# A change to a kernel

A Trainium2 kernel in raw Bass. Each change is traced through the code before it is run; then its result is given, and at the end why.

## The inputs

From the reference program:

~~~python
kernel_name = 'mk_conv_attn_hybrid_d4_conv_nhwc768_r4_392624'
~~~

The reference program's inputs, by name, type and shape:

~~~text
x: float32 [8, 32, 32, 192]
L0_conv_Wqkv: float32 [192, 576]
L0_conv_bqkv: float32 [576]
L0_conv_Wproj: float32 [192, 192]
L0_conv_bproj: float32 [192]
L0_conv_rel_pos_h: float32 [64, 16]
L0_conv_rel_pos_w: float32 [64, 16]
L1_conv_qkv_w: float32 [144, 48]
L1_conv_proj_w: float32 [192, 192]
L1_conv_proj_b: float32 [192]
L2_attn_w_qkv: float32 [192, 576]
L2_attn_w_proj: float32 [192, 192]
L2_attn_b_proj: float32 [192]
L2_ffn_Wd: float32 [16, 192]
L2_ffn_Wg: float32 [4, 16]
L2_ffn_We: float32 [4, 16, 16]
L2_ffn_be: float32 [4, 16]
L2_ffn_Wu: float32 [192, 16]
L2_ffn_gamma: float32 [192]
L3_attn_Wq: float32 [192, 192]
L3_attn_Wk: float32 [192, 192]
L3_attn_Wv: float32 [192, 192]
L3_attn_Wp: float32 [192, 192]
L3_attn_bp: float32 [192]
L3_attn_tvk: float32 [30, 16]
L3_attn_thk: float32 [30, 16]
L3_attn_tvv: float32 [30, 16]
L3_attn_thv: float32 [30, 16]
L3_ffn_gate_w: float32 [192, 6]
L3_ffn_gate_b: float32 [6]
L3_ffn_w1: float32 [6, 192, 768]
L3_ffn_b1: float32 [6, 768]
L3_ffn_w2: float32 [6, 768, 192]
L3_ffn_b2: float32 [6, 192]
~~~

## The kernel

This version passes the check below. Parts that the changes do not touch are left out, as marked.

~~~python
from contextlib import ExitStack
import numpy as np
import concourse.bass as bass
from concourse import mybir
F32 = mybir.dt.float32
BF16 = mybir.dt.bfloat16
ALU = mybir.AluOpType
ACT = mybir.ActivationFunctionType
AX = mybir.AxisListType.X
B, HW, C = 8, 1024, 192
NH, D = 12, 16
P = 128
T = HW // P
G, CG = 2, 96
HEADS = B * NH
# ... lines 16 to 24 left out
    def sb(self, name, shape, dt=F32):
        return self.ctx.enter_context(self.nc.sbuf_tensor(f"{self.name}_{name}", shape, dt))
    def ps(self, name, shape, dt=F32):
        return self.ctx.enter_context(self.nc.psum_tensor(f"{self.name}_{name}", shape, dt))
    def sem(self, name):
        self.sems.append(self.nc.alloc_semaphore(name=f"{self.name}_{name}"))
        return self.sems[-1]
# ... lines 32 to 42 left out
    def __init__(self, st, kind, eps, X, ident, gavg, J, bank, filled, emptied, rows=CG, early=False):
        self.early = early
        self.kind, self.eps, self.X, self.ident, self.gavg = kind, eps, X, ident, gavg
        self.J, self.bank, self.filled, self.emptied = J, bank, filled, emptied
# ... lines 47 to 54 left out
        self.s_passed = st.sem("norm_wait_passed")
# ... lines 56 to 125 left out
        def step(ins, n):
            ins.then_inc(self.s_chain, 1)
            dve.wait_ge(self.s_chain, CH * b + n)
# ... lines 129 to 169 left out
        rows = [st.sb(f"rows{i}", [P, 4, 3 * C]) for i in range(2)]
        s_w = st.sem("weights_loaded")
        s_ones = st.sem("ones_ready")
        s_st = [st.sem(f"rows{i}_stored") for i in range(2)]
# ... lines 174 to 245 left out
    rows = 3 * w
# ... lines 247 to 280 left out
def relative_terms(nc, kind, scr, w):
    W = (32, 32) if kind == "L0" else (33, 31)
    EXT = (63, 63) if kind == "L0" else (65 + 33, 61 + 31)
    NI = 2
# ... lines 285 to 288 left out
    J, NB, NU = len(jobs), 8, 2
    with Stage(nc, f"{kind}R") as st:
# ... lines 291 to 304 left out
            def load(u, gr):
                for g in range(G):
                    for i in range(NI):
                        sp.dma_start(qT[u][:, g * NI + i, :],
                                     scr["q"][bass.ds((gr * NI + i) * NH + 6 * g, 6), :, :].rearrange("h r n -> (h r) n")).then_inc(s_q[u], 16)
            def store(gr):
                for h in range(2):
                    for ax in range(2):
                        sp.wait_ge(emptied[0], J // 2 * gr + (ends[h, ax] + 2) // 2)
                        sp.wait_ge(emptied[1], J // 2 * gr + (ends[h, ax] + 1) // 2)
                        for g in range(G):
                            for i in range(NI):
                                sp.dma_start(scr[f"rel{ax}"][gr * 4 * NI + 4 * i + 2 * g + h, 0:3 * W[ax], :],
                                             stage[ax][:, g * NI + i, :]).then_inc(s_out[ax], 16)
# ... lines 319 to 348 left out
        def empty(eng, which):
            with eng.Fori(0, B // NI // NU) as i:
                for u in range(NU):
                    gr = i * NU + u
                    for n, (h, ax, j, _, _, pieces) in enumerate(jobs):
# ... lines 354 to 359 left out
                        for k, (col, cnt, runs, tok0, step, far) in enumerate(pieces):
# ... lines 361 to 368 left out
                            ins = nc.scalar.copy(d, s) if which == 0 else nc.vector.tensor_copy(d, s)
                        ins.then_inc(emptied[which], 1)
        def turned(buf, tok0, step, cnt, runs):
            first = tok0 - tok0 % step if kind == "L0" else 1
# ... lines 373 to 380 left out
def project_heads(nc, kind, X, VH, scr, cst, w):
# ... lines 382 to 384 left out
    NB = 6
    with Stage(nc, f"{kind}A") as st:
# ... lines 387 to 389 left out
        def bank(n):
# ... lines 391 to 402 left out
        first = st.sb("first", [CG, 2])
# ... lines 404 to 412 left out
        def _(sp):
            def load(dst, src):
                sp.dma_start(dst, src).then_inc(s_w, 16)
                nw[0] += 16
# ... lines 417 to 429 left out
            def store(b):
                for n, dst, src in ((NK, scr["q"], qT), (NV, scr["k"], kT)):
                    if kind == "L3" and n == NV:
                        sp.wait_ge(s_first, b + 1)
                    else:
                        sp.wait_ge(emptied[0], J // 2 * b + n // 2)
                        sp.wait_ge(emptied[1], J // 2 * b + n // 2)
                    sp.sem_inc(s_sp, 1)
                    for g in range(G):
                        sp.dma_start(dst[bass.ds(b * NH + 6 * g, 6), :, :].rearrange("h r n -> (h r) n"),
                                     src[:, g, :]).then_inc(s_qk_out, 16)
# ... lines 441 to 488 left out
        def empty(eng, which, b, last):
            def copy(dst, src):
                return nc.scalar.copy(dst, src) if which == 0 else nc.vector.tensor_copy(dst, src)
            if kind == "L0":
                eng.wait_ge(s_rows[which], 16 * (b + 1))
                eng.wait_ge(filled, J * b)
                copy(qs[which][:, :, :].rearrange("p t (j d) -> p j t d", j=NH), qk[which][:, :, :, :]).then_inc(s_tok[which], 1)
            for n in range(NQ + which, J, 2):
# ... lines 497 to 515 left out
                else:
                    t = n - NV
                    copy(VH[:, bass.ds(b * NH, NH), t, :], bank(n)[:, 0:C].rearrange("p (h d) -> p h d", h=NH)).then_inc(emptied[which], 1)
# ... lines 519 to 542 left out
        def _(dve):
            dve.wait_ge(s_w, nw[0])
            def image(b, last):
                if kind == "L3":
                    norm.dve(nc, dve, b)
                empty(dve, 1, b, last)
            if kind == "L3":
                norm.dve_stats(nc, dve, 0)
                norm.dve_tok(nc, dve, 0)
# ... lines 552 to 591 stand in the diff
        s_mx = st.sem("max_taken")
        s_mt = st.sem("max_transposed")
        s_mc = st.sem("max_copied")
        s_mo = st.sem("max_stored")
        s_spw = st.sem("sync_wait_passed")
# ... lines 597 to 608 stand in the diff
        def pos(eng, s, v):
            if not isinstance(v, int) or v > 0:
                eng.wait_ge(s, v)
        def groups(eng, steps):
            for u in range(NU):
                steps(u, u, 0)
            with eng.Fori(1, LAST) as i:
                for u in range(NU):
                    steps(i * NU + u, u, i)
            for u in range(NU):
                steps(LAST * NU + u, u, LAST)
        def ahead(H, u, i, n):
# ... lines 621 to 844 stand in the diff
        s_done = st.sem("image_reordered")
        @block.sync
        def _(sp):
            for b in range(B):
# ... lines 849 to 852 left out
def project_out(nc, name, X, source, Wp, bp, cst):
    with Stage(nc, name) as st:
        J, NB = 4 + T, 6
# ... lines 856 to 864 left out
        s_tr = [st.sem("transposed_scalar"), st.sem("transposed_vector")]
# ... lines 866 to 870 left out
        def _(sp):
            sp.dma_start(wp[:, :, :], Wp.rearrange("(k c) n -> c k n", k=G)).then_inc(s_w, 16)
            sp.dma_start(bias[:, :], bp.broadcast_to([P, C])).then_inc(s_w, 16)
            if dram:
                def load(b, u):
                    sp.dma_start(a[u][:, :, :],
                                 source[1][b, :, :].rearrange("(t p) c -> p t c", p=P)).then_inc(s_a[u], 16)
# ... lines 878 to 890 left out
        def _(pe):
            pe.wait_ge(s_w, 32)
            with pe.Fori(0, B // 2) as i:
                for u in range(2):
# ... lines 895 to 897 left out
                    for n in range(4):
                        k, half = n // 2, n % 2
# ... lines 900 to 902 left out
                            mm = nc.tensor.transpose(ring[0:CG, n, q * P:(q + 1) * P], src, cst["ident"][:, :])
                        mm.then_inc(filled, 1)
                    for t in range(T):
                        n = 4 + t
                        pe.wait_ge(s_tr[0], 2 * (b + 1))
                        pe.wait_ge(s_tr[1], 2 * (b + 1))
# ... lines 909 to 915 left out
        def _(act):
            with act.Fori(0, B // 2) as i:
                for u in range(2):
# ... lines 919 to 923 left out
                    for n in (0, 2):
                        act.wait_ge(filled, J * b + n + 1)
                        nc.scalar.copy(aT[:, n // 2, 0:512], ring[0:CG, n, :]).then_inc(s_tr[0], 1)
        @block.vector
        def _(dve):
            with dve.Fori(0, B) as b:
                for n in (1, 3):
                    dve.wait_ge(filled, J * b + n + 1)
                    nc.vector.tensor_copy(aT[:, n // 2, 512:HW], ring[0:CG, n, :]).then_inc(s_tr[1], 1)
# ... lines 933 to 937 left out
def project_dilated(nc, X, planes, cst, Wqkv):
    MT = 3
    J, NB = 4 + 2 * MT * 2, 6
    with Stage(nc, "L1A") as st:
# ... lines 942 to 944 left out
        def bank(n):
# ... lines 946 to 950 left out
        s_st = st.sem("planes_stored")
# ... lines 952 to 989 left out
def attend_dilated(nc, planes, y, cst):
    SETS, KK, PL = 3, 9, 8
# ... lines 992 to 994 left out
    with Stage(nc, "L1B") as st:
        raw = [st.sb(f"raw{c}", [P, HW]) for c in range(3)]
# ... lines 997 to 1006 left out
        planesum = st.sb("planesum", [P, PL])
        spread = st.sb("spread", [KK * PL, KK, P])
# ... lines 1009 to 1012 left out
        s_c = st.sem("constants_loaded")
        s_z = st.sem("borders_zeroed")
        s_ld = [st.sem(f"set{i}_loaded") for i in range(SETS)]
# ... lines 1016 to 1019 left out
        s_exp = st.sem("probs_ready")
# ... lines 1021 to 1030 left out
        def pos(eng, s, v):
            if not isinstance(v, int) or v > 0:
                eng.wait_ge(s, v)
# ... lines 1034 to 1047 left out
            def load(n, i):
                for c in range(3):
                    sp.dma_start(raw[c][:, :], planes[bass.ds(n * 384 + c * P, P), :]).then_inc(s_ld[i], 16)
# ... lines 1051 to 1079 left out
        def _(pe):
            pe.wait_ge(s_c, 32)
            def scores(U, hf, nb):
                if nb == 0:
                    pos(pe, s_sub, U - 1)
                pe.wait_ge(s_prod, 9 * U + nb + 1)
                for t in range(4):
                    c = t * KK * PL + nb * PL
                    mm = nc.tensor.matmul(SC[:, hf, c:c + PL], prod[(hf + nb) % 2][:, t, :], planesum[:, :],
                                          start=True, stop=True)
                mm.then_inc(s_sc, 1)
# ... lines 1091 to 1095 left out
                    mm = nc.tensor.matmul(YT[:, hf, t * P:(t + 1) * P], av[(hf + nb) % 2][:, t, :], cst["ident"][:, :],
                                          start=(nb == 0 and t == 0), stop=(nb == KK - 1 and t == 3), skip_group_check=True)
# ... lines 1098 to 1100 left out
            def steps(g, n0, last):
                for i in range(SETS):
                    for hf in range(2):
                        U = 2 * (n0 + i) + hf
# ... lines 1105 to 1124 left out
        def _(act):
# ... lines 1126 to 1138 left out
            def steps(g, n0, last):
                for i in range(SETS):
                    n = n0 + i
                    for hf in range(2):
                        U = 2 * n + hf
# ... lines 1144 to 1163 left out
                def step(ins, k):
                    ins.then_inc(s_ch, 1)
                    dve.wait_ge(s_ch, 3 * V + k)
# ... lines 1167 to 1207 left out
        own = st.sb("own_mask", [CG, CG])
# ... lines 1209 to 1299 left out
                            mm = nc.tensor.transpose(TR[:, q, :], k3[:, t * P:(t + 1) * P], cst["ident"][0:CG, 0:CG])
# ... lines 1301 to 1404 left out
        ps = st.ps("ps", [CG, 2, NC_, 512])
        K2T, V, VT, KVT, A = (st.sb(n, [CG, NGRP, CG]) for n in ("K2T", "V", "VT", "KVT", "A"))
        eyes = st.sb("eyes", [CG, 3, CG])
        own = st.sb("own", [CG, CG])
        den = st.sb("den", [CG, NGRP])
# ... lines 1410 to 1429 left out
                    mm = nc.tensor.transpose(ps[:, 0, c, g * CG:(g + 1) * CG], K2[:, c * GC + g, :], cst["ident"][0:CG, 0:CG])
# ... lines 1431 to 1517 left out
        s_mx = st.sem("max_taken")
        s_sub = st.sem("shifted")
        s_exp = st.sem("probs_ready")
        s_sm = st.sem("sums_taken")
        s_k1 = st.sem("kernel1_ready")
        s_tr = [st.sem("copied_scalar"), st.sem("copied_vector")]
# ... lines 1524 to 1606 left out
    R, NE, J = 16, 4, 4
# ... lines 1608 to 1618 left out
        rank, routed = st.sb("rank", [P, NE]), st.sb("routed", [P, T])
# ... lines 1620 to 1661 left out
                    mm = nc.tensor.transpose(HT[0:RP, t // 4, t % 4 * P:(t % 4 + 1) * P], hs[:, t, :], cst["ident"][:, :])
# ... lines 1663 to 1671 left out
                    mm = nc.tensor.transpose(HT[0:RP, t // 4, t % 4 * P:(t % 4 + 1) * P], full[:, t, :], cst["ident"][:, :])
# ... lines 1673 to 1709 left out
                def step(ins, n):
                    ins.then_inc(s_ch, 1)
                    dve.wait_ge(s_ch, 9 * b + n)
# ... lines 1713 to 1751 left out
def relative_outputs(nc, X, VH, scr, cst, w):
    W = (33, 31)
    TR = 4
    M = 3 * D
    J = TR * 12 + T
    NB = 8
# ... lines 1758 to 1769 left out
        PR = st.sb("sums", [P, NH, T, 64])
        PI = st.sb("sums_by_triple", [P, TR, T, 64 * 3])
        vs = st.sb("pv", [P, T, C])
        ST = [[st.sb(f"sumsT{a}{i}", [3 * W[a], HW]) for i in range(2)] for a in range(2)]
        oT = st.sb("oT", [M, TR, HW])
        s_w = st.sem("weights_loaded")
        s_ld = st.sem("sums_loaded")
# ... lines 1777 to 1779 left out
        s_pew = st.sem("tensor_wait_passed")
# ... lines 1781 to 1889 left out
def experts(nc, X, cst, w):
    NE, F = 6, 768
# ... lines 1892 to 1895 left out
    with Stage(nc, "L3F") as st:
# ... lines 1897 to 1907 left out
        rank = st.sb("rank", [P, NE])
# ... lines 1909 to 1963 left out
                        mm = nc.tensor.transpose(GTp[0:NE, q * P:(q + 1) * P], Gt[:, 4 * f + q, :], cst["ident"][:, :])
# ... lines 1965 to 1980 left out
        def _(act):
            act.wait_ge(s_w, 112)
            norm.act_std(nc, act, 0)
            def image(b, last):
                norm.act(nc, act, b)
                act.wait_ge(s_d, b + 1)
                nc.scalar.activation(e_[:, :], e_[:, :], ACT.Exp).then_inc(s_e, 1)
# ... lines 1988 to 2004 left out
        def _(dve):
# ... lines 2006 to 2009 left out
            def image(b, last):
                STEPS = 15
                def step(ins, n):
                    ins.then_inc(s_ch, 1)
                    dve.wait_ge(s_ch, STEPS * b + n)
# ... lines 2015 to 2027 left out
                V.tensor_tensor(e_[:, :], m2[:, :], m1[:, :], ALU.subtract).then_inc(s_d, 1)
# ... lines 2029 to 2033 left out
                V.tensor_tensor(oh2[:, :, :], oh2[:, :, :], e_[:, :].to_broadcast([P, T, NE]), ALU.mult).then_inc(s_G, 1)
# ... lines 2035 to 2040 left out
                for e in range(-1, NE):
# ... lines 2042 to 2045 left out
                    for t in range(T):
# ... lines 2047 to 2051 left out
                        else:
                            dve.wait_ge(s_acc, OJ * b + o - T + 1)
                            V.scalar_tensor_tensor(out=xt, in0=OUT[:, o % 2, 0:C], scalar=Gt[:, t, e:e + 1], in1=xt,
                                                   op0=ALU.mult, op1=ALU.add).then_inc(s_acc, 1)
            with dve.Fori(0, B - 1) as b:
                image(b, False)
            image(B - 1, True)
INPUTS = {}
def build(nc, w, out):
    with ExitStack() as ctx:
        X = ctx.enter_context(nc.sbuf_tensor("X", [P, B * T, C], F32))
# ... lines 2063 to 2069 stand in the diff
        with nc.Block() as block:
            @block.sync
            def _(sp):
                for b in range(B):
                    sp.dma_start(X[:, b * T:(b + 1) * T, :],
                                 w["x"][b, :, :].rearrange("(t p) c -> p t c", p=P)).then_inc(s_in, 16)
                sp.dma_start(ident[:, :], w["ident"]).then_inc(s_in, 16)
                sp.dma_start(gavg[:, :], w["gavg"]).then_inc(s_in, 16)
                sp.wait_ge(s_in, 16 * (B + 2))
        def dram(name, shape):
            return nc.dram_tensor(name, shape, F32, kind="Internal").ap()
        def part(prefix):
            return {k[len(prefix):]: v for k, v in w.items() if k.startswith(prefix)}
# ... lines 2083 to 2088 stand in the diff
        with nc.sbuf_tensor("VH0", [P, HEADS, T, D], F32) as VH:
            project_flat(nc, X, scr["flat"], cst, w["L0_Wqkv"])
            project_heads(nc, "L0", X, VH, scr, cst, part("L0_"))
            relative_terms(nc, "L0", scr, part("L0_"))
            attend(nc, "L0", VH, scr, cst)
# ... lines 2094 to 2108 left out
        with nc.sbuf_tensor("VH3", [P, HEADS, T, D], F32) as VH:
# ... lines 2110 to 2119 left out
                                 X[:, b * T:(b + 1) * T, :]).then_inc(s_out, 16)
                sp.wait_ge(s_out, 16 * B)
def constants():
    c = {"ident": np.eye(P, dtype=np.float32)}
    g = np.arange(CG) // 6
# ... lines 2125 to 2136 stand in the diff
    c["tailL3"] = np.ascontiguousarray(np.concatenate([cols, own]).astype(np.float32).T.reshape(T, P, 48).transpose(1, 0, 2))
    g = np.zeros((2, 64, 81), np.float32)
    for h in range(2):
        g[h, np.arange(16), np.arange(16)] = 1
        g[h, 16:47, 16] = 1
# ... lines 2142 to 2149 left out
    row = np.arange(72)[:, None, None]
    c["spread"] = (row == np.arange(9)[None, :, None] * 8 + ch[None, None, :]).astype(np.float32)
    hd = np.arange(CG) // LM
    same = (hd[:, None] == hd[None, :]).astype(np.float32)
    c["block1"], c["block64"], c["blockneg"] = same, same / (HW // LM), (1 - same) * np.float32(-1e30)
    c["eyes"] = np.stack([k * np.eye(CG, dtype=np.float32) for k in (7, 15, 13)], 1)
    c["rank"] = np.tile(np.arange(6, 0, -1, dtype=np.float32), (P, 1))
# ... lines 2157 to 2162 stand in the diff
    o = np.zeros((width, 3, own + 1, 3, D), np.float32)
    for h in range(3):
        o[:, h, :, h] = rows[idx]
    return o.reshape(width * 3, own + 1, 3 * D)
def head_table(rows):
# ... lines 2168 to 2225 left out
~~~

## The check

Each version is built for the chip and then run in the instruction-level simulator with its race detector on. The run must end, and the outputs must be finite and agree with the reference within bounds. A version can fail by a data race, a semaphore race, a deadlock, NaN or inf, wrong values, a read of memory that it has not written, or a refusal by the build. The simulator fills memory that was never written with NaN and refuses most reads of bytes that still belong to an earlier tile.

## Change 1, to the kernel above

~~~diff
--- before.py
+++ after.py
@@ -552,40 +552,41 @@
             with dve.Fori(0, B - 1) as b:
                 image(b, False)
             image(B - 1, True)
-QROW, KROW, MROW = 64, 80, 96
+NBUF = 6
 def attend(nc, kind, VH, scr, cst):
-    W = (32, 32) if kind == "L0" else (33, 31)
-    CT = 32 if kind == "L0" else 64
-    NC = P // CT
-    TW = 17 if kind == "L0" else 81
-    NU = 3
-    HQ = 512
+    L0 = kind == "L0"
+    W = (32, 32) if L0 else (33, 31)
+    OWN = (16, 0) if L0 else (0, 16)
+    CT = 32 if L0 else 64
+    TW = 34 if L0 else 81
+    NU, HQ, NPT, NR = NBUF, 512, 6, 3
+    UNITS = 1 if L0 else 2
+    QH, MH = 3 * D, 3 * D + 1
+    HALF = (0, 64)
     with Stage(nc, f"{kind}B") as st:
-        RAW = st.sb("raw", [96, HW])
-        REST = st.sb("rest", [96, HW])
-        QS = [st.sb(f"QS{u}", [97, 3, HW], BF16) for u in range(NU)]
-        KS = [st.sb(f"KS{u}", [97, 2, HW], BF16) for u in range(NU)]
-        VA = [st.sb(f"VA{u}", [P, T, CT]) for u in range(NU)]
-        PT = [st.sb(f"PT{f}", [P, T, HQ]) for f in range(2)]
-        nmax = st.sb("nmax", [P, T])
-        rden = st.sb("rden", [P, 2, 4])
-        SW = D if kind == "L0" else 64
-        ON = [st.sb(f"ON{f}", [P, 4, SW]) for f in range(2)]
+        RAW = [st.sb(f"raw{i}", [P, HW]) for i in range(2)]
+        KQ = [st.sb(f"kq{i}", [P, 2, P]) for i in range(2)]
+        PK = [st.sb(f"kq_parts{i}", [P, 5, P], BF16) for i in range(2)]
+        QS = [st.sb(f"QS{u}", [P, 4, HW], BF16) for u in range(NU)]
+        KS = [st.sb(f"KS{u}", [P, 2, HQ], BF16) for u in range(NU)]
+        VA = [st.sb(f"VA{i}", [P, T, CT]) for i in range(3)]
+        PT = st.sb("PT", [P, NPT, 2, HQ])
+        nmax = st.sb("nmax", [P, 2, T])
+        rden = st.sb("rden", [P, 2, 8])
+        ON = [st.sb(f"ON{f}", [P, 8, D] if L0 else [P, 4, 64]) for f in range(2)]
         OT = [st.sb(f"OT{f}", [P, HQ]) for f in range(2)]
         gather = st.sb("gather", [P, TW])
-        ST = st.ps("ST", [P, 3, HQ])
-        M = st.ps("M", [P, 2, HQ])
+        MR = st.sb("max_rows", [T, P], BF16)
+        R = st.ps("R", [P, 2 * NR, HQ])
         O = st.ps("O", [P, 2, 512])
-        MT = st.ps("MT", [T, P])
-        MR = st.sb("max_rows", [T, P], BF16)
         s_c = st.sem("constants_loaded")
-        s_z = st.sem("zeroed")
-        s_oh = st.sem("onehot_copied")
+        s_one = st.sem("ones_set")
+        s_oh = st.sem("marks_copied")
         s_ld = st.sem("head_loaded")
-        s_part = st.sem("pool_step")
-        s_split = st.sem("parts_ready")
-        s_kd = st.sem("key_parts_moved")
-        s_qd = st.sem("query_parts_doubled")
+        s_kq = st.sem("key_query_part_step")
+        s_tq = st.sem("query_side_part_step")
+        s_pks = st.sem("key_query_parts_stored")
+        s_kd = st.sem("key_query_parts_placed")
         s_va = st.sem("values_ready")
         s_passed = st.sem("pool_wait_passed")
         s_mf = st.sem("max_scores_filled")
@@ -597,12 +598,12 @@
         s_mr = st.sem("max_row_ready")
         s_st = st.sem("scores_ready")
         s_exp = st.sem("probs_ready")
-        s_pv = st.sem("half_summed")
+        s_pv = st.sem("batch_summed")
         s_ot = st.sem("sums_copied")
         s_tr = st.sem("sums_transposed")
         s_pew = st.sem("tensor_wait_passed")
         s_dn = st.sem("reciprocal_ready")
-        s_on = st.sem("half_normalised")
+        s_on = st.sem("unit_normalised")
         s_po = [st.sem(f"sums_stored{f}") for f in range(2)]
         LAST = HEADS // NU - 1
         block = st.block()
@@ -621,224 +622,307 @@
             if isinstance(H, int) and H + n >= HEADS:
                 return None
             return H + n, (u + n) % NU, i + (u + n) // NU
+        def score_pair(u, j):
+            p = (u + 2 * j) % NR
+            return R[:, 2 * p:2 * p + 2, :]
+        def max_pair(u, j):
+            p = (u + 2 * j + 1) % NR
+            return R[:, 2 * p:2 * p + 2, :]
+        def max_tile(H, u, i, j):
+            nxt = ahead(H, u, i, 1 if j < 2 else 2)
+            return None if nxt is None else nxt + ((j + 6) % T,)
+        def batch_slots(b):
+            return [(2 * b + s, b, s) if L0 else (2 * b + s, 2 * (b % 2) + s, b // 2) for s in range(2)]
         @block.sync
         def _(sp):
-            sp.dma_start(RAW[0:64, :], cst[f"onehot{kind}"]).then_inc(s_c, 16)
+            sp.dma_start(RAW[0][:, 0:HQ], cst[f"marks{kind}"]).then_inc(s_c, 16)
             sp.dma_start(gather[:, :], cst[f"gather{kind}"]).then_inc(s_c, 16)
-            for u in range(NU):
+            for u in range(3):
                 sp.dma_start(VA[u][:, :, D:CT], cst[f"tail{kind}"]).then_inc(s_c, 16)
             sp.wait_ge(s_oh, 1)
             def load(H, u, i):
-                sp.dma_start(RAW[0:W[0], :], scr["rel0"][i, u:3 * W[0]:3, :]).then_inc(s_ld, 16)
-                sp.dma_start(RAW[W[0]:64, :], scr["rel1"][i, u:3 * W[1]:3, :]).then_inc(s_ld, 16)
-                sp.dma_start(RAW[QROW:QROW + D, :], scr["q"][H, :, :]).then_inc(s_ld, 16)
-                sp.dma_start(RAW[KROW:KROW + D, :], scr["k"][H, :, :]).then_inc(s_ld, 16)
+                pos(sp, s_kq, 4 * (H - 1))
+                sp.sem_inc(s_spw, 1)
+                pos(sp, s_tq, 4 * (H - 1))
+                sp.sem_inc(s_spw, 1)
+                raw, kq, h3 = RAW[u % 2], KQ[u % 2], u % 3
+                sp.dma_start(kq[:, 0, :], scr["k"][H, :, :].rearrange("d (c n) -> (d c) n", n=P)).then_inc(s_ld, 16)
+                sp.dma_start(kq[:, 1, :], scr["q"][H, :, :].rearrange("d (c n) -> (d c) n", n=P)).then_inc(s_ld, 16)
+                i3 = i * (NU // 3) + u // 3
+                for h in range(2):
+                    own = 3 * OWN[h] + h3
+                    sp.dma_start(raw[HALF[h]:HALF[h] + W[1], :], scr["rel1"][i3, h3:3 * W[1]:3, :]).then_inc(s_ld, 16)
+                    sp.dma_start(raw[HALF[h] + W[1]:HALF[h] + QH, :], scr["rel0"][i3, own:own + 3 * (QH - W[1] - 1) + 1:3, :]).then_inc(s_ld, 16)
+                    sp.dma_start(raw[HALF[h] + QH:HALF[h] + 64, :], scr["q"][H, :, :]).then_inc(s_ld, 16)
+            def store_parts(H, u):
+                sp.wait_ge(s_kq, 4 * (H + 1))
+                sp.sem_inc(s_spw, 1)
+                pos(sp, s_kd, 96 * (H - NU + 1))
+                sp.sem_inc(s_spw, 1)
+                parts, pk = scr["parts"][u, :, :, :].rearrange("b d (c n) -> (d c) b n", n=P), PK[u % 2]
+                sp.dma_start(parts[:, 3:6, :], pk[:, 0:5:2, :]).then_inc(s_pks, 16)
+                sp.dma_start(parts[:, 1:3, :], pk[:, 1:4:2, :]).then_inc(s_pks, 16)
+                sp.dma_start(parts[:, 0:7:6, :], pk[:, 1:3, :]).then_inc(s_pks, 16)
             def place(H, u):
-                sp.wait_ge(s_split, H + 1)
-                for p in range(2):
-                    sp.dma_start(KS[u][QROW:QROW + D, p, :], QS[u][KROW:KROW + D, 0, :]).then_inc(s_kd, 16)
-                sp.dma_start(KS[u][KROW:KROW + D, :, :], QS[u][KROW:KROW + D, 1:3, :]).then_inc(s_kd, 16)
-                sp.wait_ge(s_kd, 48 * (H + 1))
-                sp.dma_start(QS[u][KROW:KROW + D, 0:2, :], QS[u][QROW:QROW + D, 0:2, :]).then_inc(s_qd, 16)
-                sp.dma_start(QS[u][KROW:KROW + D, 2, :], QS[u][QROW:QROW + D, 0, :]).then_inc(s_qd, 16)
+                sp.wait_ge(s_pks, 48 * (H + 1))
+                sp.sem_inc(s_spw, 1)
+                pos(sp, s_st, 8 * (H - NU + 1))
+                sp.sem_inc(s_spw, 1)
+                parts = scr["parts"][u, :, :, :].rearrange("b d n -> (b d) n")
+                for h in range(2):
+                    keys = slice(HQ * h, HQ * h + HQ)
+                    sp.dma_start(KS[u][HALF[h] + QH:HALF[h] + 64, 0, :], parts[3 * D:4 * D, keys]).then_inc(s_kd, 16)
+                    sp.dma_start(KS[u][HALF[h]:HALF[h] + QH, 1, :], parts[4 * D:7 * D, keys]).then_inc(s_kd, 16)
+                    sp.dma_start(QS[u][HALF[h]:HALF[h] + QH, 3, :], parts[0:3 * D, :]).then_inc(s_kd, 16)
             def row(H, u):
                 sp.wait_ge(s_mc, H + 1)
                 sp.sem_inc(s_spw, 1)
-                pos(sp, s_st, 16 * (H - 2))
+                pos(sp, s_mr, 32 * H)
                 sp.sem_inc(s_spw, 1)
                 sp.dma_start(scr["max"].rearrange("o (t n) -> (o t) n", t=T), MR[:, :]).then_inc(s_mo, 16)
                 sp.wait_ge(s_mo, 16 * (H + 1))
                 sp.sem_inc(s_spw, 1)
-                sp.dma_start(QS[u][MROW:MROW + 1, 0, :], scr["max"]).then_inc(s_mr, 16)
-                sp.sem_inc(s_spw, 1)
+                for h in range(2):
+                    sp.dma_start(QS[u][HALF[h] + QH:HALF[h] + MH, 3, :], scr["max"]).then_inc(s_mr, 16)
+            def store_sums(H, u):
+                for f in range(UNITS):
+                    sp.wait_ge(s_on, UNITS * H + f + 1)
+                    sp.sem_inc(s_spw, 1)
+                    o = u % 2 if L0 else f
+                    rows = scr[f"sums{kind}"][H, :, :] if L0 else scr[f"sums{kind}"][H, HQ * f:HQ * f + HQ, :]
+                    sp.dma_start(rows.rearrange("(q p) d -> p q d", p=P), ON[o][:, :, :]).then_inc(s_po[o], 16)
             load(0, 0, 0)
-            place(0, 0)
             load(1, 1, 0)
-            place(1, 1)
-            load(2, 2, 0)
-            row(0, 0)
+            for n in range(3):
+                store_parts(n, n)
+                place(n, n)
+                load(n + 2, n + 2, 0)
+                if n == 1:
+                    row(0, 0)
             def steps(H, u, i):
-                for f in range(2):
-                    if f == 1:
-                        nxt = ahead(H, u, i, 2)
-                        if nxt is not None:
-                            place(nxt[0], nxt[1])
-                        nxt = ahead(H, u, i, 3)
-                        if nxt is not None:
-                            sp.sem_inc(s_spw, 1)
-                            load(*nxt)
-                        nxt = ahead(H, u, i, 1)
-                        if nxt is not None:
-                            row(nxt[0], nxt[1])
-                    if not isinstance(H, int) or H >= 1:
-                        store(H - 1, f)
-            def store(H, f):
-                sp.wait_ge(s_on, 2 * H + f + 1)
-                sp.dma_start(scr[f"sums{kind}"][H, HQ * f:HQ * f + HQ, :].rearrange("(q p) d -> p q d", p=P),
-                             ON[f][:, :, :]).then_inc(s_po[f], 16)
+                nxt = ahead(H, u, i, 3)
+                if nxt is not None:
+                    store_parts(nxt[0], nxt[1])
+                nxt = ahead(H, u, i, 1)
+                if nxt is not None:
+                    row(nxt[0], nxt[1])
+                nxt = ahead(H, u, i, 3)
+                if nxt is not None:
+                    place(nxt[0], nxt[1])
+                if not isinstance(H, int) or H >= 1:
+                    store_sums(H - 1, u - 1)
+                nxt = ahead(H, u, i, 5)
+                if nxt is not None:
+                    load(*nxt)
             groups(sp, steps)
+            store_sums(HEADS - 1, HEADS - 1)
             for f in range(2):
-                store(HEADS - 1, f)
-            for f in range(2):
-                sp.wait_ge(s_po[f], 16 * HEADS)
+                sp.wait_ge(s_po[f], 16 * HEADS * UNITS // 2)
         @block.gpsimd
         def _(pool):
-            pool.wait_ge(s_z, 1)
-            pool.wait_ge(s_c, 32 + 16 * NU)
             for u in range(NU):
-                for p in range(2):
-                    c = nc.gpsimd.tensor_copy(KS[u][0:64, p, :], RAW[0:64, :])
+                c = nc.gpsimd.memset(KS[u][:, 1, :], 1.0)
+            c.then_inc(s_one, 1)
+            pool.wait_ge(s_c, 32 + 16 * 3)
+            for u in range(NU):
+                c = nc.gpsimd.tensor_copy(KS[u][:, 0, :], RAW[0][:, 0:HQ])
             c.then_inc(s_oh, 1)
             def prepare(H, u, i):
-                pool.wait_ge(s_ld, 64 * (H + 1))
-                pos(pool, s_st, 16 * (H - 2))
+                def step(ins, s, n):
+                    ins.then_inc(s, 1)
+                    pool.wait_ge(s, 4 * H + n)
+                    pool.sem_inc(s_passed, 1)
+                raw, kq, pk, q = RAW[u % 2], KQ[u % 2], PK[u % 2], QS[u]
+                pool.wait_ge(s_ld, 128 * (H + 1))
                 pool.sem_inc(s_passed, 1)
-                nc.gpsimd.tensor_copy(QS[u][0:96, 0, :], RAW[:, :]).then_inc(s_part, 1)
-                pool.wait_ge(s_part, 3 * H + 1)
+                pos(pool, s_pks, 48 * (H - 1))
                 pool.sem_inc(s_passed, 1)
-                nc.gpsimd.tensor_tensor(REST[:, :], RAW[:, :], QS[u][0:96, 0, :], ALU.subtract).then_inc(s_part, 1)
-                pool.wait_ge(s_part, 3 * H + 2)
+                step(nc.gpsimd.tensor_copy(pk[:, 0:2, :], kq[:, :, :]), s_kq, 1)
+                step(nc.gpsimd.tensor_tensor(kq[:, :, :], kq[:, :, :], pk[:, 0:2, :], ALU.subtract), s_kq, 2)
+                step(nc.gpsimd.tensor_copy(pk[:, 2:4, :], kq[:, :, :]), s_kq, 3)
+                nc.gpsimd.tensor_tensor(pk[:, 4, :], kq[:, 0, :], pk[:, 2, :], ALU.subtract).then_inc(s_kq, 1)
+                pos(pool, s_st, 8 * (H - NU + 1))
                 pool.sem_inc(s_passed, 1)
-                nc.gpsimd.tensor_copy(QS[u][0:96, 1, :], REST[:, :]).then_inc(s_part, 1)
-                pool.wait_ge(s_part, 3 * H + 3)
+                step(nc.gpsimd.tensor_copy(q[:, 0, :], raw[:, :]), s_tq, 1)
+                step(nc.gpsimd.tensor_tensor(raw[:, :], raw[:, :], q[:, 0, :], ALU.subtract), s_tq, 2)
+                step(nc.gpsimd.tensor_copy(q[:, 1, :], raw[:, :]), s_tq, 3)
+                nc.gpsimd.tensor_tensor(q[:, 2, :], raw[:, :], q[:, 1, :], ALU.subtract).then_inc(s_tq, 1)
+            def values(H, u):
+                pos(pool, s_pv, 4 * (H - 2))
                 pool.sem_inc(s_passed, 1)
-                nc.gpsimd.tensor_tensor(QS[u][0:96, 2, :], REST[:, :], QS[u][0:96, 1, :], ALU.subtract).then_inc(s_split, 1)
-                pos(pool, s_pv, 2 * (H - 2))
-                pool.sem_inc(s_passed, 1)
-                nc.gpsimd.tensor_copy(VA[u][:, :, 0:D], VH[:, H, :, :]).then_inc(s_va, 1)
-            prepare(0, 0, 0)
-            prepare(1, 1, 0)
+                nc.gpsimd.tensor_copy(VA[u % 3][:, :, 0:D], VH[:, H, :, :]).then_inc(s_va, 1)
+            for n in range(3):
+                prepare(n, n, 0)
+            for n in range(2):
+                values(n, n)
             def steps(H, u, i):
+                nxt = ahead(H, u, i, 3)
+                if nxt is not None:
+                    prepare(*nxt)
                 nxt = ahead(H, u, i, 2)
                 if nxt is not None:
-                    prepare(*nxt)
+                    values(nxt[0], nxt[1])
             groups(pool, steps)
         @block.tensor
         def _(pe):
             pe.wait_ge(s_oh, 1)
-            def max_scores(H, u, i, t):
+            pe.wait_ge(s_one, 1)
+            def max_scores(pair, H, u, t):
                 if t == 0:
-                    pe.wait_ge(s_kd, 48 * (H + 1))
-                    pe.wait_ge(s_qd, 32 * (H + 1))
-                pos(pe, s_mx, T * H + t)
-                for j in range(2):
-                    mm = nc.tensor.matmul(M[:, j, :], QS[u][0:96, 0, t * P:(t + 1) * P], KS[u][0:96, 0, j * HQ:(j + 1) * HQ],
+                    pe.wait_ge(s_kd, 96 * (H + 1))
+                    pe.wait_ge(s_tq, 4 * (H + 1))
+                for h in range(2):
+                    rows = slice(HALF[h], HALF[h] + 64)
+                    mm = nc.tensor.matmul(pair[:, h, :], QS[u][rows, 0, t * P:(t + 1) * P], KS[u][rows, 0, :],
                                           start=True, stop=True)
                 mm.then_inc(s_mf, 1)
-            def max_rows(H):
+            def scores(u, j, kp, f):
+                pair = score_pair(u, j)
+                for part, (n, side) in enumerate(((64, 0), (64, 0), (64, 0), (MH, 1))):
+                    for h in range(2):
+                        rows = slice(HALF[h], HALF[h] + n)
+                        mm = nc.tensor.matmul(pair[:, h, :], KS[u][rows, side, kp * P:(kp + 1) * P],
+                                              QS[u][rows, part, f * HQ:(f + 1) * HQ], start=(part == 0), stop=(part == 3))
+                mm.then_inc(s_st, 1)
+            def max_rows(H, u, bank):
                 pe.wait_ge(s_mx, T * (H + 1))
                 pos(pe, s_mc, H)
                 pe.sem_inc(s_pew, 1)
-                nc.tensor.transpose(MT[:, :], nmax[:, :], cst["ident"][:, :]).then_inc(s_mt, 1)
-            def pv(g, H, u, f, r):
-                if r == 0:
-                    pe.wait_ge(s_exp, T * (g + 1))
-                    if f == 0:
-                        pe.wait_ge(s_va, H + 1)
-                    pos(pe, s_on, g - 1)
-                for c in range(NC):
-                    kt = c * (T // NC) + r
-                    mm = nc.tensor.matmul(O[c * CT:(c + 1) * CT, f, :], VA[u][:, kt, :], PT[f][:, kt, :],
-                                          start=(r == 0), stop=(r == T // NC - 1))
-                if r == T // NC - 1:
-                    mm.then_inc(s_pv, 1)
-            def turn(g, f):
+                nc.tensor.transpose(O[0:T, bank, 0:P], nmax[:, u % 2, :], cst["ident"][:, :]).then_inc(s_mt, 1)
+            def pv(H, u, b):
+                pe.wait_ge(s_exp, 8 * H + 2 * b + 2)
+                if b == 0:
+                    pe.wait_ge(s_va, H + 1)
+                    if not isinstance(H, int) or H + 1 < HEADS:
+                        pe.wait_ge(s_mc, H + 2)
+                if b == 0 or (b == 2 and not L0):
+                    pos(pe, s_on, H - 1 if L0 else 2 * H + b // 2 - 1)
+                pe.sem_inc(s_pew, 1)
+                for slot, kp, f in batch_slots(b):
+                    for h in range(2):
+                        c, bank = (2 * f + h, u % 2) if L0 else (h, f)
+                        mm = nc.tensor.matmul(O[c * CT:(c + 1) * CT, bank, :], VA[u % 3][:, kp + 4 * h, :],
+                                              PT[:, (8 * u + slot) % NPT, h, :], start=(kp == 0), stop=(kp == 3))
+                mm.then_inc(s_pv, 1)
+            def turn(g, bank):
                 pe.wait_ge(s_ot, g + 1)
                 pe.sem_inc(s_pew, 1)
                 for q in range(4):
-                    mm = nc.tensor.matmul(O[:, f, q * TW:(q + 1) * TW], OT[f][:, q * P:(q + 1) * P], gather[:, :],
+                    mm = nc.tensor.matmul(O[:, bank, q * TW:(q + 1) * TW], OT[bank][:, q * P:(q + 1) * P], gather[:, :],
                                           start=True, stop=True)
                 mm.then_inc(s_tr, 1)
-            for t in range(T):
-                max_scores(0, 0, 0, t)
-            max_rows(0)
+            for n in range(14):
+                pos(pe, s_mx, n - 2)
+                p = n % NR
+                max_scores(R[:, 2 * p:2 * p + 2, :], n // T, n // T, n % T)
+                if n == T - 1:
+                    max_rows(0, 0, 0)
+            pe.wait_ge(s_mx, 14)
             def steps(H, u, i):
-                nxt = ahead(H, u, i, 1)
-                for f in range(2):
-                    for kt in range(T):
-                        if kt == 0 and f == 0:
-                            pe.wait_ge(s_mr, 16 * (H + 1))
-                        j = 16 * H + 8 * f + kt
-                        pos(pe, s_exp, j - 2)
-                        for part, (rows, side) in enumerate(((97, 0), (96, 0), (96, 1))):
-                            mm = nc.tensor.matmul(ST[:, (8 * f + kt + 16 * u) % 3, :], KS[u][0:rows, side, kt * P:(kt + 1) * P],
-                                                  QS[u][0:rows, part, f * HQ:(f + 1) * HQ], start=(part == 0), stop=(part == 2))
-                        mm.then_inc(s_st, 1)
-                        if f == 0 and nxt is not None:
-                            max_scores(*nxt, kt)
-                        if f == 1 and kt == 2 and nxt is not None:
-                            max_rows(nxt[0])
-                        g = 2 * H + f - 1
-                        if kt == 2 and (not isinstance(g, int) or g >= 1):
-                            turn(g - 1, f)
-                        if kt % NC == NC - 1 and (not isinstance(g, int) or g >= 0):
-                            up = u if f == 1 else (u - 1) % NU
-                            pv(g, H if f == 1 else H - 1, up, 1 - f, kt // NC)
+                started = not isinstance(H, int) or H >= 1
+                for j in range(8):
+                    if j == 0:
+                        pe.wait_ge(s_mr, 32 * (H + 1))
+                    if isinstance(H, int) and 8 * H + j + 12 >= T * HEADS:
+                        pe.wait_ge(s_exp, 8 * H + j - 2)
+                    else:
+                        pe.wait_ge(s_mx, 8 * H + j + 13)
+                    if L0:
+                        scores(u, j, j // 2, j % 2)
+                    else:
+                        scores(u, j, j % 4, j // 4)
+                    tile = max_tile(H, u, i, j)
+                    if tile is not None:
+                        pos(pe, s_exp, 8 * H + j)
+                        max_scores(max_pair(u, j), tile[0], tile[1], tile[3])
+                    if j % 2 == 0 and j >= 4:
+                        pv(H, u, (j - 4) // 2)
+                    if j % 2 == 0 and j < 4 and started:
+                        pv(H - 1, (u - 1) % NU, 2 + j // 2)
+                    if j == 2:
+                        nxt = ahead(H, u, i, 1)
+                        if nxt is not None:
+                            bank = u % 2 if L0 else 0
+                            pos(pe, s_on, H - 1 if L0 else 2 * H - 1)
+                            max_rows(nxt[0], nxt[1], bank)
+                    if j == 3 and started:
+                        if L0:
+                            turn(H - 1, (u - 1) % 2)
+                        else:
+                            turn(2 * H - 1, 1)
+                    if j == 7 and not L0:
+                        turn(2 * H, 0)
             groups(pe, steps)
-            for r in range(T // NC):
-                pv(2 * HEADS - 1, HEADS - 1, (HEADS - 1) % NU, 1, r)
-            for f in range(2):
-                turn(2 * HEADS - 2 + f, f)
+            for b in (2, 3):
+                pv(HEADS - 1, NU - 1, b)
+            turn(UNITS * HEADS - 1, 1)
         @block.scalar
         def _(act):
+            def copy_sums(g, bank, done):
+                act.wait_ge(s_pv, done)
+                pos(act, s_tr, g - 1)
+                nc.scalar.copy(OT[bank][:, :], O[:, bank, :]).then_inc(s_ot, 1)
             def steps(H, u, i):
-                for f in range(2):
-                    pos(act, s_pv, 2 * H + f - 1)
-                    for kt in range(T):
-                        act.wait_ge(s_st, 16 * H + 8 * f + kt + 1)
-                        nc.scalar.activation(PT[f][:, kt, :], ST[:, (8 * f + kt + 16 * u) % 3, :], ACT.Exp).then_inc(s_exp, 1)
-                        if kt == 0 and (not isinstance(H, int) or H >= 1):
-                            copy_sums(2 * H + f - 2, f)
-            def copy_sums(g, f):
-                act.wait_ge(s_pv, g + 1)
-                pos(act, s_tr, g - 1)
-                nc.scalar.copy(OT[f][:, :], O[:, f, :]).then_inc(s_ot, 1)
+                for j in range(8):
+                    act.wait_ge(s_st, 8 * H + j + 1)
+                    pos(act, s_pv, 4 * H + j // 2 - 2)
+                    nc.scalar.activation(PT[:, (8 * u + j) % NPT, :, :], score_pair(u, j), ACT.Exp).then_inc(s_exp, 1)
+                    if j == 2 and (not isinstance(H, int) or H >= 1):
+                        copy_sums(UNITS * H - 1, (u - 1) % 2 if L0 else 1, 4 * H)
+                    if j == 6 and not L0:
+                        copy_sums(2 * H, 0, 4 * H + 2)
             groups(act, steps)
-            for f in range(2):
-                copy_sums(2 * HEADS - 2 + f, f)
+            copy_sums(UNITS * HEADS - 1, 1, 4 * HEADS)
         @block.vector
         def _(dve):
-            def take_max(H, t):
+            def take_max(pair, H, u, t):
                 dve.wait_ge(s_mf, T * H + t + 1)
-                if t == 0:
-                    pos(dve, s_mt, H)
-                nc.vector.tensor_reduce(nmax[:, t:t + 1], M[:, :, :].rearrange("p j n -> p (j n)"), AX, ALU.max,
+                nc.vector.tensor_reduce(nmax[:, u % 2, t:t + 1], pair.rearrange("p j n -> p (j n)"), AX, ALU.max,
                                         negate=True).then_inc(s_mx, 1)
-            def copy_rows(H):
+            def copy_rows(H, bank):
                 dve.wait_ge(s_mt, H + 1)
-                pos(dve, s_mr, 16 * H)
-                nc.vector.tensor_copy(MR[:, :], MT[:, :]).then_inc(s_mc, 1)
-            def normalise(g, H, f):
-                o = O[:, f, 0:4 * TW].rearrange("p (q w) -> p q w", q=4)
+                pos(dve, s_mo, 16 * H)
+                nc.vector.tensor_copy(MR[:, :], O[0:T, bank, 0:P]).then_inc(s_mc, 1)
+            def normalise(g, H, u, f):
+                bank = u % 2 if L0 else f
                 dve.wait_ge(s_tr, g + 1)
-                nc.vector.reciprocal(rden[:, f, :], o[:, :, D]).then_inc(s_dn, 1)
+                if L0:
+                    o = O[:, bank, 0:4 * TW].rearrange("p (q f w) -> p f q w", q=4, f=2)
+                    den = rden[:, bank, :].rearrange("p (f q) -> p f q", f=2)
+                    nc.vector.reciprocal(den, o[:, :, :, D]).then_inc(s_dn, 1)
+                    dve.wait_ge(s_dn, g + 1)
+                    pos(dve, s_po[bank], 16 * (H // 2) if isinstance(H, int) else 8 * (H - u % 2))
+                    nc.vector.tensor_tensor(ON[bank][:, :, :].rearrange("p (f q) d -> p f q d", f=2), o[:, :, :, 0:D],
+                                            den.to_broadcast([P, 2, 4, D]), ALU.mult).then_inc(s_on, 1)
+                    return
+                o = O[:, bank, 0:4 * TW].rearrange("p (q w) -> p q w", q=4)
+                den = rden[:, bank, 0:4]
+                nc.vector.reciprocal(den, o[:, :, D]).then_inc(s_dn, 1)
                 dve.wait_ge(s_dn, g + 1)
-                pos(dve, s_po[f], 16 * H)
-                last = nc.vector.tensor_tensor(ON[f][:, :, :], o[:, :, TW - SW:TW] if kind == "L3" else o[:, :, 0:D],
-                                               rden[:, f, :].to_broadcast([P, 4, SW]), ALU.mult)
-                if kind == "L3":
-                    last = nc.vector.tensor_tensor(VH[:, H, 4 * f:4 * f + 4, :], o[:, :, 0:D],
-                                                   rden[:, f, :].to_broadcast([P, 4, D]), ALU.mult)
-                last.then_inc(s_on, 1)
-            for u in range(NU):
-                i = nc.vector.memset(KS[u][MROW:MROW + 1, 0, :], 1.0)
-            i.then_inc(s_z, 1)
-            for t in range(T):
-                take_max(0, t)
-            copy_rows(0)
+                pos(dve, s_po[bank], 16 * H)
+                nc.vector.tensor_tensor(ON[bank][:, :, :], o[:, :, D + 1:TW], den.to_broadcast([P, 4, 64]), ALU.mult)
+                nc.vector.tensor_tensor(VH[:, H, 4 * f:4 * f + 4, :], o[:, :, 0:D], den.to_broadcast([P, 4, D]),
+                                        ALU.mult).then_inc(s_on, 1)
+            for n in range(14):
+                p = n % NR
+                take_max(R[:, 2 * p:2 * p + 2, :], n // T, n // T, n % T)
+                if n == T - 1:
+                    copy_rows(0, 0)
             def steps(H, u, i):
-                nxt = ahead(H, u, i, 1)
-                for f in range(2):
-                    if f == 1 and nxt is not None:
-                        copy_rows(nxt[0])
-                    for t in range(T):
-                        if t == 3 and (not isinstance(H, int) or H >= 1):
-                            normalise(2 * H + f - 2, H - 1, f)
-                        if f == 0 and nxt is not None:
-                            take_max(nxt[0], t)
+                for j in range(8):
+                    tile = max_tile(H, u, i, j)
+                    if tile is not None:
+                        take_max(max_pair(u, j), tile[0], tile[1], tile[3])
+                    if j == 2:
+                        nxt = ahead(H, u, i, 1)
+                        if nxt is not None:
+                            copy_rows(nxt[0], u % 2 if L0 else 0)
+                    if j == 3 and (not isinstance(H, int) or H >= 1):
+                        normalise(UNITS * H - 1, H - 1, (u - 1) % NU, 1)
+                    if j == 7 and not L0:
+                        normalise(2 * H, H, u, 0)
             groups(dve, steps)
-            for f in range(2):
-                normalise(2 * HEADS - 2 + f, HEADS - 1, f)
+            normalise(UNITS * HEADS - 1, HEADS - 1, NU - 1, 1)
 def reorder_heads(nc, heads, tokens):
     with Stage(nc, "reorder") as st:
         block = st.block()
@@ -2063,7 +2147,7 @@
         ident = ctx.enter_context(nc.sbuf_tensor("ident", [P, P], F32))
         gavg = ctx.enter_context(nc.sbuf_tensor("gavg", [CG, CG], F32))
         cst = {"ident": ident, "gavg": gavg}
-        for k in ("onehotL0", "onehotL3", "tailL0", "tailL3", "gatherL0", "gatherL3", "planesum", "spread", "block64", "block1", "blockneg", "eyes", "rank", "routed"):
+        for k in ("marksL0", "marksL3", "tailL0", "tailL3", "gatherL0", "gatherL3", "planesum", "spread", "block64", "block1", "blockneg", "eyes", "rank", "routed"):
             cst[k] = w[k]
         s_in = ctx.enter_context(nc.semaphore("inputs_loaded"))
         s_out = ctx.enter_context(nc.semaphore("output_stored"))
@@ -2083,6 +2167,7 @@
         scr = {"q": dram("scr_q", [HEADS, D, HW]), "k": dram("scr_k", [HEADS, D, HW]),
                "rel0": dram("scr_rel0", [HEADS // 3, 99, HW]), "rel1": dram("scr_rel1", [HEADS // 3, 96, HW])}
         scr["max"] = nc.dram_tensor("scr_max", [1, HW], BF16, kind="Internal").ap()
+        scr["parts"] = nc.dram_tensor("scr_parts", [NBUF, 7, D, HW], BF16, kind="Internal").ap()
         scr["sumsL0"] = dram("scr_sumsL0", [HEADS, HW, D])
         scr["flat"] = dram("scr_flat", [3, B, HW, C])
         scr["tokens"] = dram("scr_tokens", [B, HW, C])
@@ -2125,12 +2210,12 @@
     c["gavg"] = ((g[:, None] == g[None, :]) / 6.0).astype(np.float32)
     m = np.arange(HW)
     k = np.arange(32)[:, None]
-    c["onehotL0"] = np.concatenate([m // 32 == 31 - k, m % 32 == 31 - k]).astype(np.float32)
+    c["marksL0"] = key_marks(m % 32 == 31 - k, m // 32 == 31 - k, (16, 0), 16)
     row, col = np.where(m > 0, (m - 1) // 31, -1), np.where(m > 0, (m - 1) % 31, -1)
-    c["onehotL3"] = np.concatenate([row == np.arange(33)[:, None], col == np.arange(31)[:, None]]).astype(np.float32)
+    c["marksL3"] = key_marks(col == np.arange(31)[:, None], row == np.arange(33)[:, None], (0, 16), 17)
     c["tailL0"] = np.zeros((P, T, 16), np.float32)
     c["tailL0"][:, :, 0] = 1
-    c["gatherL0"] = np.tile(np.eye(32, 17, dtype=np.float32), (4, 1))
+    c["gatherL0"] = np.kron(np.eye(2, dtype=np.float32), np.tile(np.eye(32, 17, dtype=np.float32), (2, 1)))
     side = np.where(m < 512, 0, 16)
     own = (row - side == np.arange(17)[:, None]) & (row >= 0)
     cols = np.where(m > 0, col, 30) == np.arange(31)[:, None]
@@ -2157,6 +2242,10 @@
     tok = np.arange(T)[None, :] * P + np.arange(P)[:, None]
     c["routed"] = (tok >= 5).astype(np.float32)
     return c
+def key_marks(both, own, first, count):
+    half = [np.concatenate([both[:, 512 * h:512 * h + 512], own[first[h]:first[h] + count, 512 * h:512 * h + 512],
+                            np.zeros((D, 512), bool)]) for h in range(2)]
+    return np.concatenate(half).astype(np.float32)
 def value_table(rows, width, own):
     idx = np.clip(np.arange(width)[:, None] - np.arange(own)[None, :], -14, 14) + 15
     idx = np.concatenate([idx, np.zeros((width, 1), int)], 1)
~~~

### Trace

1. Hunks in order.
   - The `attend` constants and buffers change: NU is 6, RAW, KQ and PK are pairs, there are six QS and KS, three VA, and PT has six slots. PSUM is R with six banks and O with two.
   - The semaphores are renamed.
   - The helpers `score_pair`, `max_pair`, `max_tile` and `batch_slots` are new, and all five engine programs are rewritten.
   - `build` takes the names `marksL0`/`marksL3` and a DRAM `scr["parts"]` [6,7,16,1024] in bf16.
   - `constants` gets `key_marks` and a new `gatherL0`.

2. Space, L3 case, in bytes per partition.
   - Outside: X 49152, VH3 49152, ident 512, gavg 384, sum 99200.
   - Stage: RAW 8192, KQ 2048, PK 2560, QS 49152, KS 12288, VA 6144, PT 24576, nmax 64, rden 64, ON 2048, OT 4096, gather 324, MR 256, sum 111812.
   - The total is 211012. The Trainium skill's SBUF page gives 224 minus 16 KiB, about 208 KiB, so about 1,800 remain and small padding fits. PSUM is 6 + 2 = 8 banks, exactly full.

3. Arithmetic of the split.
   - PK holds k1, q1, k2, q2, k3. Stores: blocks 3:6 get k1,k2,k3; 1:3 get q1,q2; 0 and 6 get q1,k2. So `parts` is q1,q1,q2,k1,k2,k3,k2.
   - Side 0 rows 48..63 are k1 against q1,q2,q3 (three passes). Side 1 rows 0..47 are k2,k3,k2 against q1,q1,q2. Row 48 is 1.0 against the negated maximum.
   - These are the six wanted products plus the shift. Rows 49..63 of QS part 3 are never written; `MH` = 49 stops before them.

4. Do the marks match the loaded terms?
   - L0: 32 column rows, then 16 own rows. Keys below 512 have m//32 in 0..15, so k is 16..31, matching OWN 16.
   - L3: 31 + 17 rows. Keys below 512 have rows 0..16, the rest 16..32; `own` = 48 + h3, whose last row for h3 = 2 is 50 + 48 = 98, inside 99.
   - `i3 = 2i + u//3` reaches 31 of 32. Both halves of RAW are filled completely: 32+16+16 or 31+17+16 = 64.

5. R ring. Per head 16 uses; 16H mod 3 = u mod 3, so the pair formulas continue across heads.
   - Scores j reuse the pair of max tile j-2, overall number 8H+j+12, so the wait `8 * H + j + 13` is exact.
   - Max j reuses scores j-1, covered by `s_exp` 8H+j.
   - H=0, j=0: pair 0 last held tile 12; max takes pair 1, tile 13, covered by the wait for 14.
   - H=94, j=4: 752+4+12 = 768, so the branch changes. The pair's last user is exp j-3, and `8 * H + j - 2` covers it. Tile 767 is issued at H=94, j=1, which is consistent.

6. PT ring: exp e writes slot e%6 and needs batch (e-6)//2 done, count e//2-2, as `4 * H + j // 2 - 2` states. The tensor engine issues that batch after scores e-2 or earlier, so no circle forms. The slot map wraps cleanly, since 48 mod 6 = 0.

7. O banks, L0.
   - Step H, j=2: `max_rows(H+1)` uses bank u%2, last used by head H-2; `s_on` ≥ H-1 covers it.
   - `pv(H,0)` at j=4 waits `s_mc` ≥ H+2, so the vector read of that bank is over.
   - The scalar copy and the turn of H-1 use the other bank.
   
   L3: bank 0 holds units 2H. Its last was 2H-2, covered by 2H-1; bank 1's b=2 waits 2H. `turn` follows `s_ot` each time.
   
   Groups started in one bank sit at partitions 32c or 64c, different quadrants, which the skill's PSUM page keeps independent. The two row tiles of the scores write different banks.

8. Input buffers.
   - `load(H)` waits `s_kq`, `s_tq` ≥ 4(H-1), so head H-2 is finished with RAW and KQ.
   - PK waits `s_pks` 48(H-1), covering store H-2. DRAM parts wait `s_kd` 96(H-5), covering place H-6.
   - QS and KS wait `s_st` 8(H-5), covering scores H-6; the max matmuls on them came earlier on the same in-order engine.
   - VA waits 4(H-2) batches, covering head H-3.
   - MR waits `s_mo` 16H and `scr["max"]` waits `s_mr` 32H.
   - nmax parity: head H+2 writes after `copy_rows(H)` saw the transpose.

9. Is KS side 1 ordered against the memset? SP waits only `s_oh`, not `s_one`. Each Q7 core handles its instructions in FIFO order and completion needs all eight, so the later copy's increment implies the memset is complete. The tensor engine waits on both.

10. DMA counts: a load is 8 DMAs (128), parts 3 (48), place 6 (96), row 2 (32), constants 5 (80). All match. Yet `load(0,0,0)` and `load(1,1,0)` are now issued back to back on `s_ld`. Can part of load 1 meet the pool's wait for 128?
    - On silicon the skill's DMA page says yes.
    - `s_kd` is shared by place 0 and place 1 too, with SP's `s_pks` wait for 96 between them.
    - The removed code had the exposure too: `s_qd` received place 0 and place 1 with no wait by SP between, while the tensor engine waited for 32. That version passed. This suggests the detector orders one queue's increments, but it does not prove it. The risk stays open.

11. Deadlock, preamble.
    - SP: loads 0 and 1, parts 0 (kq 4), place 0, load 2, parts 1, place 1, load 3, then row 0 waits `s_mc` 1. Heads 0 and 1 are placed by then, so tiles 0..7 and `max_rows` proceed.
    - Place 2 follows, before the tensor engine needs it at H=0, j=2.
    
    Steady step H: parts H+3 needs load H+3, issued at H-2. Row H+1 needs j=2 only, and place H+3 is needed at step H+1. `store_sums(H-1)` needs j=3. No cycle.
    
    Tail: `pv(95, 2..3)`, copy waits 384, turn 95 or 191. Final `s_po` is 768 in L0 and 1536 in L3, both reached.

12. Normalise. L0 column q*34 + f*17 + d matches `gatherL0`, kron(eye 2, [64,17]) = [128,34]. The operands have three free dimensions beside the partition, within the three-dimensional patterns of tensor_tensor. `8 * (H - u % 2)`: H=5, u=5 gives 32 = 16*(5//2). `store_sums(H-1, -1)` gives bank 1, right for an odd head. L3 `D + 1:TW` is 17:81, 64 wide.

13. Weighing. Values, ring reuse, bank use, space and progress all close. The riskiest new access is the pool's read of RAW and KQ with two loads in flight on `s_ld`; `pool.wait_ge(s_ld, 128 * (H + 1))` closes it only if one queue's increments count as ordered, as the earlier `s_qd` suggests. Next is the margin of about 1,800 bytes. The forecast is a pass, with a semaphore race as the main alternative.

Verdict before the run: it passes the check (chance of passing: 77 in 100).

### Result

The version failed with a semaphore race.

~~~text
SemaphoreRace: Pool (I-2550) waits for semaphore $105 L0B_head_loaded >= 128, which can be met by SP (I-1574) (incremented it to 16), SP (I-1575) (incremented it to 32), SP (I-1576) (incremented it to 48), SP (I-1577) (incremented it to 64), SP (I-1578) (incremented it to 80), SP (I-1579) (incremented it to 96), SP (I-1580) (incremented it to 112), SP (I-1581) (incremented it to 128) and also by SP (I-1579) (incremented it to 96), SP (I-1580) (incremented it to 112), SP (I-1581) (incremented it to 128), SP (I-1584) (incremented it to 144), SP (I-1585) (incremented it to 160), SP (I-1586) (incremented it to 176), SP (I-1587) (incremented it to 192), SP (I-1588) (incremented it to 208): on hardware the wait may pass after either.
~~~

## Trying a fix

Step 10 found it: `load(0, 0, 0)` and `load(1, 1, 0)` share `s_ld`, so 3 DMAs of the first and 5 of the second also make 128. `s_kd` is shared between heads too. Each gets one semaphore per head parity, because same-parity heads are already ordered.

~~~diff
--- before.py
+++ after.py
@@ -583,9 +583,9 @@
         s_one = st.sem("ones_set")
         s_oh = st.sem("marks_copied")
-        s_ld = st.sem("head_loaded")
+        s_lds = [st.sem(f"head_loaded{i}") for i in range(2)]
         s_kq = st.sem("key_query_part_step")
         s_tq = st.sem("query_side_part_step")
         s_pks = st.sem("key_query_parts_stored")
-        s_kd = st.sem("key_query_parts_placed")
+        s_kds = [st.sem(f"key_query_parts_placed{i}") for i in range(2)]
         s_va = st.sem("values_ready")
         s_passed = st.sem("pool_wait_passed")
@@ -646,5 +646,5 @@
                 pos(sp, s_tq, 4 * (H - 1))
                 sp.sem_inc(s_spw, 1)
-                raw, kq, h3 = RAW[u % 2], KQ[u % 2], u % 3
+                raw, kq, h3, s_ld = RAW[u % 2], KQ[u % 2], u % 3, s_lds[u % 2]
                 sp.dma_start(kq[:, 0, :], scr["k"][H, :, :].rearrange("d (c n) -> (d c) n", n=P)).then_inc(s_ld, 16)
                 sp.dma_start(kq[:, 1, :], scr["q"][H, :, :].rearrange("d (c n) -> (d c) n", n=P)).then_inc(s_ld, 16)
@@ -658,5 +658,5 @@
                 sp.wait_ge(s_kq, 4 * (H + 1))
                 sp.sem_inc(s_spw, 1)
-                pos(sp, s_kd, 96 * (H - NU + 1))
+                pos(sp, s_kds[u % 2], 48 * (H - u % 2 - NU + 2))
                 sp.sem_inc(s_spw, 1)
                 parts, pk = scr["parts"][u, :, :, :].rearrange("b d (c n) -> (d c) b n", n=P), PK[u % 2]
@@ -669,5 +669,5 @@
                 pos(sp, s_st, 8 * (H - NU + 1))
                 sp.sem_inc(s_spw, 1)
-                parts = scr["parts"][u, :, :, :].rearrange("b d n -> (b d) n")
+                parts, s_kd = scr["parts"][u, :, :, :].rearrange("b d n -> (b d) n"), s_kds[u % 2]
                 for h in range(2):
                     keys = slice(HQ * h, HQ * h + HQ)
@@ -734,5 +734,5 @@
                     pool.sem_inc(s_passed, 1)
                 raw, kq, pk, q = RAW[u % 2], KQ[u % 2], PK[u % 2], QS[u]
-                pool.wait_ge(s_ld, 128 * (H + 1))
+                pool.wait_ge(s_lds[u % 2], 64 * (H - u % 2) + 128)
                 pool.sem_inc(s_passed, 1)
                 pos(pool, s_pks, 48 * (H - 1))
@@ -770,5 +770,5 @@
             def max_scores(pair, H, u, t):
                 if t == 0:
-                    pe.wait_ge(s_kd, 96 * (H + 1))
+                    pe.wait_ge(s_kds[u % 2], 48 * (H - u % 2) + 96)
                     pe.wait_ge(s_tq, 4 * (H + 1))
                 for h in range(2):
~~~

Load H follows the pool's wait for load H-2 through `s_kq`. Place H follows the tensor engine's wait for place H-2, because `row` waits on `s_mc` first. Counts stay 128 and 96 per head, halved in rate per semaphore; NU = 6 keeps u and H of one parity. No buffer is added and no wait gains a new dependency. The remaining risk is a fault elsewhere in the long rewrite that the first stop hid. Chance of passing: 77 in 100.

The patched version passed the check.

The run confirms that one semaphore per head parity satisfies the check; the patched version was not run on a chip. The patch cures the fault on `s_ld` and adds no order between neighbouring heads. The `s_kds` hunks never ran alone, so no run shows that the check needed them. It gives up no overlap, only two more semaphores per `attend` stage.

## Why change 1 failed

The deciding rule is on the Trainium skill's DMA page: two DMAs in flight on one semaphore can fill each other's count. Before the change, `load(1, 1, 0)` came after `place(0, 0)`, whose `sp.wait_ge(s_split, H + 1)` showed that load 0 had been consumed.

A chip is exposed too: the skill page reports stale reads on trn2 from this pattern, which here could mean stale `raw` or `kq`.

The trace in hindsight. Step 10 found the place, cited the silicon rule, and then let it stand as a likely pass on "one queue's increments" being ordered. Its only support was the old `s_qd`. The step's "no wait by SP between" is false: the old `place(1, 1)` waits on `s_split` for 2 and on `s_kd` for 96 before it adds to `s_qd`. Neither wait names `s_qd`, but the step did not weigh what they order, so the old code is not shown to have had the same exposure. Why the checker was silent is not shown, and that silence was no evidence of order on `s_ld`.

The better comparison was the old `s_ld`, whose separation of load 0 from load 1 the change removed.

The patched version counts `s_kd` by parity, and there the wait of step 8 still shows that place H-6 landed. Step 13 repeated the assumption of step 10 as the line that "closes" the risk. The space total of 211012 and the ring counts recount correctly.

To carry over. When a change issues DMA batches further ahead on one counting semaphore, and a wait counts only the earlier batch, check that the next batch's increments are ordered after that wait or after the increments that it counts. If they are not, give the next batch another semaphore. The order of issue on the queue, or a neighbour the checker let pass, is not proof of that order.
